# A change to a kernel

A Trainium2 kernel in Tile for eight cores. Each change is traced through the code before it is run; then its result is given, and at the end why.

## The inputs

From the reference program:

~~~python
kernel_name = 'mk_adaln_d1_jaxref_r8_d4ba2e'
~~~

The reference program's inputs, by name, type and shape, before any split over the cores:

~~~text
L0_attn_hidden_states: bfloat16 [4, 512, 256]
L0_attn_W_in: bfloat16 [3080, 256]
L0_attn_conv_w: bfloat16 [2560, 4]
L0_attn_conv_b: bfloat16 [2560]
L0_attn_A: bfloat16 [8]
L0_attn_D: bfloat16 [8]
L0_attn_dt_bias: bfloat16 [8]
L0_attn_norm_weight: bfloat16 [512]
L0_attn_W_out: bfloat16 [256, 512]
L0_ffn_factors: bfloat16 [8, 256, 256]
L0_ffn_bias: bfloat16 [256]
L0_c: bfloat16 [4, 256]
L0_wmod: bfloat16 [256, 1536]
~~~

## The kernel

This version passes the check below. Lines that stand in the diff are not repeated here, as marked.

~~~python
import numpy as np
import ml_dtypes
import concourse.bass as bass
import concourse.tile as tile
from concourse import mybir
from concourse.libnrt import PhysicalAddress, get_fabric, logical_to_physical_core_id
BF = mybir.dt.bfloat16
# ... lines 8 to 14 stand in the diff
    ab = ("core_a", "core_b")
    return {
        "L0_attn_hidden_states": (ab, None, None),
        "L0_c": (ab, None),
        "L0_attn_A": ("hbm",),
        "L0_attn_D": ("hbm",),
        "L0_attn_dt_bias": ("hbm",),
        "L0_attn_norm_weight": ("hbm",),
        "L0_attn_W_out": (None, "hbm"),
# ... lines 24 to 38 stand in the diff
    x_d = ins["L0_attn_hidden_states"]
    win = ins["L0_attn_W_in"]
    cw_d, cb_d = ins["L0_attn_conv_w"], ins["L0_attn_conv_b"]
# ... lines 42 to 411 stand in the diff
                    cc.remote_dma(gath[:, tau, r, :], fin[:, tau, :], remote_sem=cc.sems[2 + tau], pid=dst.pnc, routing_id=dst.rid, dma_engine_mask=mask)
                    if r == 0:
                        n = 0
                        for q in range(8):
# ... lines 416 to 423 stand in the diff
~~~

## The check

Each version is built for the chip and then run in the instruction-level simulator with its race detector on. The run must end, and the outputs must be finite and agree with the reference within bounds. A version can fail by a data race, a semaphore race, a deadlock, NaN or inf, wrong values, a read of memory that it has not written, or a refusal by the build. The simulator fills memory that was never written with NaN and refuses most reads of bytes that still belong to an earlier tile. Tile gives a tile its slot at its first write; tiles of one tag take their slots in the order in which the code first writes them, while other ready work may be reordered; a deadlock over slots is found when the kernel is built. The race detector takes semaphore waits and drains, with what follows from them, as order. Queue order serves between TensorE's matmuls and transposes, except in the row-tile case below; on another engine it does not order a compute instruction's write after an earlier compute instruction's read, whatever the distance. It also counts as data races, when nothing orders them, two engines on one PSUM bank and 32-partition quadrant, reads included; two matmuls from different row tiles of one tiling mode into one bank and quadrant; and two Pool instructions in which different Q7 cores both read or both write the same 16 partitions, the cores being counted from each operand's start partition. A wait on an engine's compute instruction covers its earlier compute instructions. Most reads of SBUF or PSUM bytes last written under another tensor's name are refused, padding included.

## Change 1, to the kernel above

~~~diff
--- before.py
+++ after.py
@@ -8,7 +8,7 @@
 F32 = mybir.dt.float32
 ACT = mybir.ActivationFunctionType
 ALU = mybir.AluOpType
-AX = mybir.AxisListType
+ENG = mybir.EngineType
 P = 128
 EPS = 1e-5
 def input_shard_spec():
@@ -24,15 +24,17 @@
     }
 def _mask(a, b):
     return get_fabric().get_dma_mask(a.rid, int(a.se_id), b.rid, int(b.se_id))
-def _core_table():
-    t = np.zeros((2, P, 3 * P), np.float32)
-    for h in range(2):
-        for j in range(P):
-            t[h, (h * 64 + j) % P, j] = 1.0
-        for j in range(64):
-            t[h, h * 64 + j, P + j] = 1.0
-            t[h, h * 64 + j, 2 * P + 64 + j] = 1.0
-    return t.reshape(2 * P, 3 * P).astype(ml_dtypes.bfloat16)
+def _consts():
+    i = np.arange(P)
+    t = np.zeros((P, 5 * P + 2), np.float32)
+    t[:, 0:P] = np.eye(P)
+    t[:, P : 2 * P] = i[:, None] <= i[None, :]
+    t[:, 2 * P : 3 * P] = i[:, None] > i[None, :]
+    t[:, 3 * P : 4 * P] = np.where(i[None, :] < i[:, None], -1e30, 0.0)
+    t[:, 4 * P : 5 * P] = 1.0
+    t[:64, 5 * P] = 1.0 / 64
+    t[64:, 5 * P + 1] = 1.0 / 64
+    return t.astype(ml_dtypes.bfloat16)
 def kernel(tc: tile.TileContext, ins: dict, outs: list) -> None:
     nc = tc.nc
     V, S, G, T = nc.vector, nc.scalar, nc.gpsimd, nc.tensor
@@ -42,370 +44,422 @@
     wmod = ins["L0_wmod"]
     fac = ins["L0_ffn_factors"]
     out = outs[0]
-    table = nc.inline_tensor(_core_table(), name="core_table")
+    table = nc.inline_tensor(_consts(), name="const_table")
     with (
         tc.sbuf_pool(name="sb", bufs=1) as sb,
-        tc.psum_pool(name="ps", bufs=8) as psp,
+        tc.psum_pool(name="ps", bufs=1) as psp,
         nc.allow_non_contiguous_dma(reason="small parameter loads"),
         nc.allow_low_precision(reason="bf16 operands"),
+        tc.manual_schedule(engines={ENG.PE, ENG.Activation, ENG.DVE}),
     ):
         def st(shape, dt, name):
             return sb.tile(shape, dt, name=name)
-        def ps(name, dt=F32):
-            return psp.tile([P, 512 if dt == F32 else 1024], dt, name=name, tag="ps")
+        BUFS = {"pp": 2, "cp": 3, "m": 2, "y": 1}
+        def ps(tag, name, dt=F32):
+            return psp.tile([P, 512 if dt == F32 else 1024], dt, name=name, tag=tag, bufs=BUFS[tag])
+        def mm(o, lhsT, rhs, start, stop):
+            T.matmul(o, lhsT=lhsT, rhs=rhs, start=start, stop=stop, skip_group_check=True)
+        early = tc.manual_schedule(engines={ENG.Pool, ENG.SP})
+        early.__enter__()
+        S.preload_act_table_set("natural_log_exp_and_others")
         x_sb = st([P, 4, 256], BF, "x_sb")
         xv = x_d[0].rearrange("(c p) d -> p c d", p=P)
         nc.sync.dma_start(out=x_sb[:, 0:2, :], in_=xv[:, 0:2, :])
         nc.scalar.dma_start(out=x_sb[:, 2:4, :], in_=xv[:, 2:4, :])
         c_sb = st([P, 2], BF, "c_sb")
         nc.gpsimd.dma_start(out=c_sb[:], in_=ins["L0_c"][0].rearrange("(k p) -> p k", p=P))
+        tab = st([P, 5 * P + 2], BF, "tab")
+        nc.scalar.dma_start(out=tab[:], in_=table[:, :])
+        ident, upper, lower = tab[:, 0:P], tab[:, P : 2 * P], tab[:, 2 * P : 3 * P]
+        neg, ones, blk = tab[:, 3 * P : 4 * P], tab[:, 4 * P : 5 * P], tab[:, 5 * P : 5 * P + 2]
         wm = st([P, 2, 1536], BF, "wm")
         wmv = wmod.rearrange("(k p) e -> p k e", p=P)
         nc.scalar.dma_start(out=wm[:, :, 0:512], in_=wmv[:, :, 0:512])
-        pid = nc.sync.partition_id()
-        hh = pid % 2
+        hs = nc.sync.partition_id() % 2
         w_sb = st([P, 12, 256], BF, "w_sb")
         wdt_sb = st([4, 256], BF, "wdt_sb")
-        nc.sync.dma_start(out=wdt_sb[:], in_=win[bass.ds(hh * 4 + 3072, 4), :])
-        nc.sync.dma_start(
-            out=w_sb[:, 0:2, :],
-            in_=win[bass.ds(hh * 256 + 512, 256), :].rearrange("(t p) d -> p t d", p=P),
-        )
-        nc.sync.dma_start(
-            out=w_sb[:, 2:6, :],
-            in_=win[bass.ds(hh * 512 + 1024, 512), :].rearrange("(t p) d -> p t d", p=P),
-        )
-        cw = st([P, 10, 4], BF, "cw")
-        cbias_b = st([P, 10], BF, "cbias_b")
-        for t0, n, base, step in ((0, 2, 0, 256), (2, 4, 512, 512), (6, 4, 1536, 512)):
+        nc.sync.dma_start(out=wdt_sb[:], in_=win[bass.ds(hs * 4 + 3072, 4), :])
+        for t0, n, base, step in ((0, 2, 512, 256), (2, 4, 1024, 512), (6, 4, 2048, 512), (10, 2, 0, 256)):
             nc.sync.dma_start(
-                out=cw[:, t0 : t0 + n, :],
-                in_=cw_d[bass.ds(hh * step + base, n * P), :].rearrange("(t p) k -> p t k", p=P),
+                out=w_sb[:, t0 : t0 + n, :],
+                in_=win[bass.ds(hs * step + base, n * P), :].rearrange("(t p) d -> p t d", p=P),
             )
-            nc.sync.dma_start(
-                out=cbias_b[:, t0 : t0 + n],
-                in_=cb_d[bass.ds(hh * step + base, n * P)].rearrange("(t p) -> p t", p=P),
-            )
-        nc.sync.dma_start(
-            out=w_sb[:, 6:10, :],
-            in_=win[bass.ds(hh * 512 + 2048, 512), :].rearrange("(t p) d -> p t d", p=P),
-        )
-        nc.sync.dma_start(
-            out=w_sb[:, 10:12, :],
-            in_=win[bass.ds(hh * 256, 256), :].rearrange("(t p) d -> p t d", p=P),
-        )
-        tab = st([P, 3 * P], BF, "tab")
-        nc.sync.dma_start(out=tab[:], in_=table[bass.ds(hh * P, P), :])
-        ab = st([P, 8], BF, "ab")
-        nc.gpsimd.dma_start(out=ab[:, 0:4], in_=ins["L0_attn_dt_bias"][:].partition_broadcast(P))
-        nc.gpsimd.dma_start(out=ab[:, 4:8], in_=ins["L0_attn_A"][:].partition_broadcast(P))
-        dcol_b = st([P, 2], BF, "dcol_b")
-        for h2 in range(2):
-            nc.gpsimd.dma_start(
-                out=dcol_b[h2 * 64 : h2 * 64 + 64, :],
-                in_=ins["L0_attn_D"].rearrange("(r h) -> h r", h=2)[h2].partition_broadcast(64),
-            )
-        nw_b = st([P, 2], BF, "nw_b")
-        nc.gpsimd.dma_start(out=nw_b[:], in_=ins["L0_attn_norm_weight"].rearrange("(k p) -> p k", p=P))
         wout_sb = st([P, 2, 256], BF, "wout_sb")
-        nc.scalar.dma_start(out=wout_sb[:], in_=ins["L0_attn_W_out"].rearrange("(k p) e -> p k e", p=P))
-        nc.scalar.dma_start(out=wm[:, :, 512:1536], in_=wmv[:, :, 512:1536])
-        fb = st([1, 256], BF, "fb")
-        nc.gpsimd.dma_start(out=fb[:], in_=ins["L0_ffn_bias"].rearrange("(o d) -> o d", o=1))
+        nc.sync.dma_start(out=wout_sb[:], in_=ins["L0_attn_W_out"].rearrange("(k p) e -> p k e", p=P))
+        nc.sync.dma_start(out=wm[:, :, 512:1536], in_=wmv[:, :, 512:1536])
         fac_sb = st([P, 8, 2, 256], BF, "fac_sb")
         facv = fac.rearrange("r (k p) e -> p r k e", p=P)
-        nc.scalar.dma_start(out=fac_sb[:, 0:4], in_=facv[:, 0:4])
-        nc.scalar.dma_start(out=fac_sb[:, 4:8], in_=facv[:, 4:8])
-        ident = st([P, P], BF, "ident")
-        ones = st([P, P], BF, "ones")
-        upper = st([P, P], BF, "upper")
-        lower = st([P, P], BF, "lower")
-        neg = st([P, 4, P], BF, "neg")
-        V.memset(ones[:], 1.0)
-        G.affine_select(out=ident[:], in_=ones[:], compare_op=ALU.is_equal, fill=0.0, base=0, pattern=[[-1, P]], channel_multiplier=1)
-        G.affine_select(out=upper[:], in_=ones[:], compare_op=ALU.is_ge, fill=0.0, base=0, pattern=[[1, P]], channel_multiplier=-1)
-        G.affine_select(out=lower[:], in_=ones[:], compare_op=ALU.is_gt, fill=0.0, base=0, pattern=[[-1, P]], channel_multiplier=1)
-        V.memset(neg[:], 0.0)
-        G.affine_select(out=neg[:], in_=neg[:], compare_op=ALU.is_ge, fill=-30000.0, base=0, pattern=[[0, 4], [1, P]], channel_multiplier=-1)
+        xo_sb = st([P, 2, 256], BF, "xo_sb")
+        nc.sync.dma_start(out=xo_sb[:], in_=x_d[0][bass.ds(hs * 256, 256), :].rearrange("(t p) d -> p t d", p=P))
+        for q in range(2):
+            nc.sync.dma_start(out=fac_sb[:, 4 * q : 4 * q + 4], in_=facv[:, 4 * q : 4 * q + 4])
+        pre = st([P, 10, 515], BF, "pre")
+        epsb = st([P, 1], F32, "epsb")
+        G.memset(epsb[:], EPS)
+        ab = st([P, 12], BF, "ab")
+        G.dma_start(out=ab[:, 0:4], in_=ins["L0_attn_dt_bias"][:].partition_broadcast(P))
+        G.dma_start(out=ab[:, 4:8], in_=ins["L0_attn_A"][:].partition_broadcast(P))
+        hg = nc.gpsimd.partition_id() % 2
+        cwr = st([10, 640], BF, "cwr")
+        cwv = cw_d.rearrange("(r c) k -> r (c k)", c=P)
+        cbv = cb_d.rearrange("(r c) -> r c", c=P)
+        for t0, n, base, step in ((0, 2, 0, 2), (2, 4, 4, 4), (6, 4, 12, 4)):
+            G.dma_start(out=cwr[t0 : t0 + n, 0:512], in_=cwv[bass.ds(hg * step + base, n), :])
+            G.dma_start(out=cwr[t0 : t0 + n, 512:640], in_=cbv[bass.ds(hg * step + base, n), :])
+        G.memset(pre[:, :, 0:3], 0.0)
+        G.dma_start(out=ab[:, 8:12], in_=ins["L0_attn_D"][:].partition_broadcast(P))
+        nw_b = st([P, 2], BF, "nw_b")
+        G.dma_start(out=nw_b[:], in_=ins["L0_attn_norm_weight"].rearrange("(k p) -> p k", p=P))
+        fb = st([1, 256], BF, "fb")
+        G.dma_start(out=fb[:], in_=ins["L0_ffn_bias"].rearrange("(o d) -> o d", o=1))
         mhalf = st([P, 16], F32, "mhalf")
-        V.memset(mhalf[:], -0.5)
+        G.memset(mhalf[:], -0.5)
+        def rsqrt(dst, src, name):
+            lg = st([P, src.shape[-1]], F32, name + "_lg")
+            S.activation(lg[:], src, ACT.Ln, bias=epsb[:, 0:1])
+            S.activation(dst, lg[:], ACT.Exp, scale=-0.5)
+        mv = st([P, 4, 2], F32, "ln1_mv")
+        rs1 = st([P, 4], F32, "ln1_rs")
+        st6 = st([P, 4, 6], F32, "ln1_st")
+        for g in range(2):
+            for c in (2 * g, 2 * g + 1):
+                V.bn_stats(st6[:, c, :], x_sb[:, c, :])
+            for c in (2 * g, 2 * g + 1):
+                V.bn_aggr(mv[:, c, :], st6[:, c, :])
+            rsqrt(rs1[:, 2 * g : 2 * g + 2], mv[:, 2 * g : 2 * g + 2, 1], f"ln1_{g}")
         ce = st([P, 2], F32, "ce")
         S.activation(ce[:], c_sb[:], ACT.Exp, scale=-1.0)
+        sc = st([P, 2], BF, "sc")
         V.tensor_scalar(ce[:], ce[:], 1.0, None, op0=ALU.add)
         V.reciprocal(ce[:], ce[:])
-        sc = st([P, 2], BF, "sc")
         V.tensor_tensor(sc[:], ce[:], c_sb[:], op=ALU.mult)
-        mod_ps = ps("mod_ps")
-        def mod_cols(j0, j1):
-            for j in range(j0, j1):
-                for k in range(2):
-                    T.matmul(mod_ps[:, j : j + 1], lhsT=wm[:, k, j * P : (j + 1) * P], rhs=sc[:, k : k + 1], start=(k == 0), stop=(k == 1))
-        mod_cols(0, 4)
-        ca1 = st([P, 2], F32, "ca1")
-        sa = st([P, 2], F32, "sa")
-        V.tensor_scalar(ca1[:], mod_ps[:, 2:4], 1.0, None, op0=ALU.add)
-        V.tensor_copy(sa[:], mod_ps[:, 0:2])
-        def layernorm(src_aps, n, tagname):
-            stats = st([P, n, 6], F32, tagname + "_st")
-            mv = st([P, n, 2], F32, tagname + "_mv")
-            rs = st([P, n], F32, tagname + "_rs")
-            for i in range(n):
-                V.bn_stats(stats[:, i, :], src_aps[i])
-                V.bn_aggr(mv[:, i, :], stats[:, i, :])
-            G.tensor_scalar(rs[:], mv[:, :, 1], EPS, None, op0=ALU.add)
-            G.tensor_tensor(rs[:], rs[:], mhalf[:, 0:n], op=ALU.pow)
-            return mv, rs
+        mod_ps = ps("m", "mod_ps")
+        for j in range(4):
+            for k in range(2):
+                mm(mod_ps[:, j : j + 1], wm[:, k, j * P : (j + 1) * P], sc[:, k : k + 1], k == 0, k == 1)
+        xn = st([P, 4, 256], BF, "xn")
+        xT = ps("pp", "xT", BF)
+        for c in range(4):
+            V.tensor_scalar(xn[:, c, :], x_sb[:, c, :], mv[:, c, 0:1], rs1[:, c : c + 1], op0=ALU.subtract, op1=ALU.mult)
+            for k in range(2):
+                T.transpose(xT[:, k * 512 + c * P : k * 512 + (c + 1) * P], xn[:, c, k * P : (k + 1) * P], ident)
+        msa = st([P, 4], F32, "msa")
+        V.tensor_copy(msa[:, 0:2], mod_ps[:, 0:2])
+        V.tensor_scalar(msa[:, 2:4], mod_ps[:, 2:4], 1.0, None, op0=ALU.add)
         hT = st([P, 2, 512], BF, "hT")
-        xn = st([P, 4, 256], BF, "xn")
-        for g in range(2):
-            mv, rs = layernorm([x_sb[:, 2 * g + i, :] for i in range(2)], 2, f"ln1_{g}")
-            tp = ps(f"xT{g}", BF)
-            for i in range(2):
-                c = 2 * g + i
-                V.tensor_scalar(xn[:, c, :], x_sb[:, c, :], mv[:, i, 0:1], rs[:, i : i + 1], op0=ALU.subtract, op1=ALU.mult)
-                for k in range(2):
-                    T.transpose(tp[:, k * 256 + i * P : k * 256 + (i + 1) * P], xn[:, c, k * P : (k + 1) * P], ident[:])
-            for k in range(2):
-                V.tensor_scalar(hT[:, k, g * 256 : (g + 1) * 256], tp[:, k * 256 : (k + 1) * 256], ca1[:, k : k + 1], sa[:, k : k + 1], op0=ALU.mult, op1=ALU.add)
+        V.tensor_scalar(hT[:, 0, :], xT[:, 0:512], msa[:, 2:3], msa[:, 0:1], op0=ALU.mult, op1=ALU.add)
+        S.activation(hT[:, 1, :], xT[:, 512:1024], ACT.Identity, bias=msa[:, 1:2], scale=msa[:, 3:4])
         wT = st([P, 2, 12 * P], BF, "wT")
         wdtT = st([P, 2, 4], BF, "wdtT")
-        dps = ps("dps", BF)
+        dps = ps("y", "dps", BF)
         for k in range(2):
             T.transpose(dps[:, k * 4 : k * 4 + 4], wdt_sb[:, k * P : (k + 1) * P], ident[0:4, 0:4])
         V.tensor_copy(wdtT[:], dps[:, 0:8].rearrange("p (k e) -> p k e", k=2))
-        def load_w(t0, n, eng):
-            wp = ps(f"wp{t0}", BF)
+        def load_w(t0, n, eng, tag):
+            wp = ps(tag, f"wp{t0}", BF)
             for k in range(2):
                 for i in range(n):
-                    T.transpose(wp[:, (k * n + i) * P : (k * n + i + 1) * P], w_sb[:, t0 + i, k * P : (k + 1) * P], ident[:])
+                    T.transpose(wp[:, (k * n + i) * P : (k * n + i + 1) * P], w_sb[:, t0 + i, k * P : (k + 1) * P], ident)
             src = wp[:, 0 : 2 * n * P].rearrange("p (k e) -> p k e", k=2)
             dst = wT[:, :, t0 * P : (t0 + n) * P]
-            if eng is S:
-                S.copy(dst, src)
-            else:
-                V.tensor_copy(dst, src)
-        load_w(0, 2, V)
-        load_w(2, 4, S)
-        load_w(6, 4, V)
-        load_w(10, 2, S)
-        dt_ps = ps("dt_ps")
+            (S.copy if eng is S else V.tensor_copy)(dst, src)
+        load_w(0, 2, S, "cp")
+        dt_ps = ps("m", "dt_ps")
         for c in range(4):
             for k in range(2):
-                T.matmul(dt_ps[:, c * 4 : c * 4 + 4], lhsT=hT[:, k, c * P : (c + 1) * P], rhs=wdtT[:, k, :], start=(k == 0), stop=(k == 1))
-        dtr = st([P, 16], F32, "dtr")
-        V.tensor_tensor(dtr[:].rearrange("p (c h) -> p c h", h=4), dt_ps[:, 0:16].rearrange("p (c h) -> p c h", h=4), ab[:, 0:4].unsqueeze(1).broadcast_to([P, 4, 4]), op=ALU.add)
-        dte = st([P, 16], F32, "dte")
+                mm(dt_ps[:, c * 4 : c * 4 + 4], hT[:, k, c * P : (c + 1) * P], wdtT[:, k, :], k == 0, k == 1)
+        load_w(2, 4, S, "cp")
+        dtr = st([P, 4, 4], F32, "dtr")
+        V.tensor_tensor(dtr[:], dt_ps[:, 0:16].rearrange("p (c h) -> p c h", h=4), ab[:, 0:4].unsqueeze(1).broadcast_to([P, 4, 4]), op=ALU.add)
+        dte = st([P, 4, 4], F32, "dte")
         V.scalar_tensor_tensor(dte[:], dtr[:], -1.0, dtr[:], op0=ALU.mult, op1=ALU.min)
         S.activation(dte[:], dte[:], ACT.Exp)
         S.activation(dte[:], dte[:], ACT.Ln, bias=1.0)
-        dt = st([P, 16], F32, "dt")
+        dt = st([P, 4, 4], F32, "dt")
         V.scalar_tensor_tensor(dt[:], dtr[:], 0.0, dte[:], op0=ALU.max, op1=ALU.add)
-        a_f = st([P, 16], F32, "a_f")
-        V.tensor_tensor(a_f[:].rearrange("p (c h) -> p c h", h=4), dt[:].rearrange("p (c h) -> p c h", h=4), ab[:, 4:8].unsqueeze(1).broadcast_to([P, 4, 4]), op=ALU.mult)
-        a_b = st([P, 16], BF, "a_b")
-        V.tensor_copy(a_b[:], a_f[:])
-        cs_ps = ps("cs_ps")
-        T.matmul(cs_ps[:, 0:16], lhsT=upper[:], rhs=a_b[:], start=True, stop=True)
-        T.matmul(cs_ps[:, 16:32], lhsT=lower[:], rhs=a_b[:], start=True, stop=True)
-        T.matmul(cs_ps[:, 32:48], lhsT=ones[:], rhs=a_b[:], start=True, stop=True)
-        E = st([P, 48], F32, "E")
-        S.activation(E[:], cs_ps[:, 0:48], ACT.Exp)
-        R = st([P, 4, 4, P], BF, "R")
-        L = st([P, 4, 4, P], BF, "L")
-        for h in range(4):
+        a_b = st([P, 4, 4], BF, "a_b")
+        an_b = st([P, 4, 4], BF, "an_b")
+        V.tensor_tensor(a_b[:], dt[:], ab[:, 4:8].unsqueeze(1).broadcast_to([P, 4, 4]), op=ALU.mult)
+        V.tensor_scalar(an_b[:], a_b[:], -1.0, None, op0=ALU.mult)
+        cwt = st([P, 4, 10], BF, "cwt")
+        cbias = st([P, 10], F32, "cbias")
+        def conv_cols():
+            cps = ps("y", "cps", BF)
+            for k in range(4):
+                T.transpose(cps[:, k * 10 : (k + 1) * 10], cwr[:, k : 512 : 4], ident[0:10, 0:10])
+            T.transpose(cps[:, 40:50], cwr[:, 512:640], ident[0:10, 0:10])
+            V.tensor_copy(cwt[:], cps[:, 0:40].rearrange("p (k t) -> p k t", k=4))
+            V.tensor_copy(cbias[:], cps[:, 40:50])
+        diag = st([P, 10, 4, P], BF, "diag")
+        def make_diag(t):
+            G.affine_select(
+                out=diag[:, t],
+                in_=cwt[:, :, t : t + 1].broadcast_to([P, 4, P]),
+                compare_op=ALU.is_equal, fill=0.0, base=0, pattern=[[0, 4], [-1, P]], channel_multiplier=1,
+            )
+        def in_proj(t, eng):
+            pp = ps("pp", f"pp{t}")
+            for k in range(2):
+                mm(pp[:], wT[:, k, t * P : (t + 1) * P], hT[:, k, :], k == 0, k == 1)
+            (S.copy if eng is S else V.tensor_copy)(pre[:, t, 3:515], pp[:])
+        xbc = st([P, 10, 512], BF, "xbc")
+        def conv(t):
+            cp = ps("cp", f"cp{t}")
+            for k in range(4):
+                mm(cp[:], diag[:, t, k, :], pre[:, t, k : k + 512], k == 0, k == 3)
+            S.activation(xbc[:, t, :], cp[:], ACT.Silu, bias=cbias[:, t : t + 1])
+        sz = st([P, 2, 512], BF, "sz")
+        def z_proj(r):
+            zp = ps("pp", f"zp{r}")
+            for k in range(2):
+                mm(zp[:], wT[:, k, (10 + r) * P : (11 + r) * P], hT[:, k, :], k == 0, k == 1)
+            S.activation(sz[:, r, :], zp[:], ACT.Silu)
+        ecs = st([P, 4, 384], BF, "ecs")
+        L = st([P, 4, 512], BF, "L")
+        def seg(h):
+            sg = ps("cp", f"seg{h}")
             for c in range(4):
-                V.tensor_scalar(R[:, h, c, :], upper[:], a_f[:, c * 4 + h : c * 4 + h + 1], None, op0=ALU.mult)
-            sg = ps(f"seg{h}")
-            T.matmul(sg[:], lhsT=ident[:], rhs=neg[:].rearrange("p a b -> p (a b)"), start=True, stop=False)
-            T.matmul(sg[:], lhsT=lower[:], rhs=R[:, h].rearrange("p a b -> p (a b)"), start=False, stop=True)
-            S.activation(L[:, h].rearrange("p a b -> p (a b)"), sg[:], ACT.Exp)
-        cwf = st([P, 10, 4], F32, "cwf")
-        V.tensor_copy(cwf[:], cw[:])
-        cbias = st([P, 10], F32, "cbias")
-        V.tensor_copy(cbias[:], cbias_b[:])
-        diag = st([P, 10, 4, P], BF, "diag")
-        for t in range(10):
-            for k in range(4):
-                e = G if t >= 4 else V
-                e.tensor_scalar(diag[:, t, k, :], ident[:], cwf[:, t, k : k + 1], None, op0=ALU.mult)
-        pre = st([P, 10, 515], BF, "pre")
-        G.memset(pre[:, :, 0:3], 0.0)
-        xbc = st([P, 10, 512], BF, "xbc")
-        for t in (0, 1, 2, 6, 3, 7, 4, 8, 5, 9):
-            pp = ps(f"pp{t}")
-            for k in range(2):
-                T.matmul(pp[:], lhsT=wT[:, k, t * P : (t + 1) * P], rhs=hT[:, k, :], start=(k == 0), stop=(k == 1))
-            if t >= 6:
-                S.copy(pre[:, t, 3:515], pp[:])
-            else:
-                V.tensor_copy(pre[:, t, 3:515], pp[:])
-            cp = ps(f"cp{t}")
-            for k in range(4):
-                T.matmul(cp[:], lhsT=diag[:, t, k, :], rhs=pre[:, t, k : k + 512], start=(k == 0), stop=(k == 3))
-            S.activation(xbc[:, t, :], cp[:], ACT.Silu, bias=cbias[:, t : t + 1])
-        sz = st([P, 4, 256], BF, "sz")
-        for g in range(2):
-            zp = ps(f"zp{g}")
-            for i in range(2):
-                c = 2 * g + i
-                for k in range(2):
-                    T.matmul(zp[:, i * 256 : (i + 1) * 256], lhsT=hT[:, k, c * P : (c + 1) * P], rhs=wT[:, k, 10 * P : 12 * P], start=(k == 0), stop=(k == 1))
-            S.activation(sz[:, 2 * g : 2 * g + 2, :].rearrange("p a b -> p (a b)"), zp[:], ACT.Silu)
-        mod2 = ps("mod2")
-        def mod_cols2(j, col):
-            for k in range(2):
-                T.matmul(mod2[:, col : col + 1], lhsT=wm[:, k, j * P : (j + 1) * P], rhs=sc[:, k : k + 1], start=(k == 0), stop=(k == 1))
+                mm(sg[:, c * P : (c + 1) * P], a_b[:, c, h : h + 1].broadcast_to([P, P]), upper, c == 0, c == 3)
+            S.activation(ecs[:, h, :], sg[:, P:512], ACT.Exp)
+            sg3 = sg[:].rearrange("p (c l) -> p c l", c=4)
+            mm(sg3, upper, an_b[:, :, h : h + 1].broadcast_to([P, 4, P]), False, False)
+            mm(sg3, ident, neg.unsqueeze(1).broadcast_to([P, 4, P]), False, True)
+            S.activation(L[:, h, :], sg[:], ACT.Exp)
+        E = st([P, 6, 4], F32, "E")
+        def decays():
+            cs = ps("m", "cs_ps")
+            mm(cs[:, 0:4], lower, a_b[:, 0, :], True, True)
+            mm(cs[:, 4:12], lower, a_b[:, 0:2, :], True, True)
+            mm(cs[:, 4:8], ones, a_b[:, 1, :], False, True)
+            mm(cs[:, 12:24], lower, a_b[:, 0:3, :], True, True)
+            mm(cs[:, 12:16], ones, a_b[:, 1, :], False, True)
+            mm(cs[:, 12:20].rearrange("p (a h) -> p a h", a=2), ones, a_b[:, 2:3, :].broadcast_to([P, 2, 4]), False, True)
+            S.activation(E[:].rearrange("p a h -> p (a h)"), cs[:, 0:24], ACT.Exp)
+        conv_cols()
+        for t in (0, 2, 6, 3, 7, 1, 4, 8, 5, 9):
+            make_diag(t)
+        in_proj(0, V)
+        in_proj(2, V)
+        decays()
+        seg(0)
+        load_w(6, 4, V, "cp")
+        in_proj(6, V)
+        seg(1)
+        in_proj(3, V)
+        seg(2)
+        in_proj(7, V)
+        load_w(10, 2, V, "cp")
+        seg(3)
+        S.preload_act_table_set("silu_and_others")
+        dD = st([P, 2, P], BF, "dD")
+        for h2 in range(2):
+            G.affine_select(
+                out=dD[h2 * 64 : h2 * 64 + 64, :, :],
+                in_=ab[h2 * 64 : h2 * 64 + 64, 8 + h2 : 12 : 2].unsqueeze(2).broadcast_to([64, 2, P]),
+                compare_op=ALU.is_equal, fill=0.0, base=h2 * 64, pattern=[[0, 2], [-1, P]], channel_multiplier=1,
+            )
+        xdt = st([P, 2, 4, P], BF, "xdt")
+        xdec = st([P, 2, 6, P], BF, "xdec")
+        def x_tokens(r):
+            xt = ps("m", f"xt{r}", BF)
+            for c in range(4):
+                T.transpose(xt[:, c * P : (c + 1) * P], xbc[:, r, c * P : (c + 1) * P], ident)
+            V.tensor_tensor(
+                xdt[:, r].rearrange("p c (h q) -> p c h q", h=2), xt[:, 0:512].rearrange("p (c h q) -> p c h q", c=4, h=2),
+                dt[:, :, 2 * r : 2 * r + 2].unsqueeze(3).broadcast_to([P, 4, 2, 64]), op=ALU.mult,
+            )
+            for off, n in ((0, 1), (1, 2), (3, 3)):
+                G.tensor_tensor(
+                    xdec[:, r, off : off + n].rearrange("p c (h q) -> p c h q", h=2), xdt[:, r, 0:n].rearrange("p c (h q) -> p c h q", h=2),
+                    E[:, off : off + n, 2 * r : 2 * r + 2].unsqueeze(3).broadcast_to([P, n, 2, 64]), op=ALU.mult,
+                )
+        bt = st([P, 4, 3, P], BF, "bt")
+        def b_tokens(h):
+            b_ps = ps("m", f"b_ps{h}", BF)
+            for c in range(3):
+                T.transpose(b_ps[:, c * P : (c + 1) * P], xbc[:, 2 + h, c * P : (c + 1) * P], ident)
+            V.tensor_copy(bt[:, h].rearrange("p a b -> p (a b)"), b_ps[:, 0:384])
+        M = st([P, 4, 512], BF, "M")
+        Cs = st([P, 4, 384], BF, "Cs")
+        def scores(h):
+            g_ps = ps("m", f"g_ps{h}")
+            for c in range(4):
+                mm(g_ps[:, c * P : (c + 1) * P], xbc[:, 2 + h, c * P : (c + 1) * P], xbc[:, 6 + h, c * P : (c + 1) * P], True, True)
+            G.tensor_tensor(Cs[:, h, :], xbc[:, 6 + h, P:512], ecs[:, h, :], op=ALU.mult)
+            V.tensor_tensor(M[:, h, :], g_ps[:], L[:, h, :], op=ALU.mult)
+        prev = st([P, 2, 3, P], BF, "prev")
+        def states(r):
+            sp = ps("m", f"s_ps{r}")
+            for off, n in ((0, 1), (1, 2), (3, 3)):
+                for h2 in range(2):
+                    for i in range(n):
+                        mm(sp[:, (n - 1) * P + h2 * 64 : (n - 1) * P + h2 * 64 + 64], bt[:, 2 * r + h2, i, :], xdec[:, r, off + i, h2 * 64 : h2 * 64 + 64], i == 0, i == n - 1)
+            V.tensor_copy(prev[:, r].rearrange("p c q -> p (c q)"), sp[:, 0:384])
+        yz = st([P, 2, 512], F32, "yz")
+        sq = st([P, 2, 512], BF, "sq")
+        rsb = st([P, 2, 8], BF, "rsb")
+        yn = st([P, 2, 512], BF, "yn")
+        def y_pair(r):
+            y = ps("y", f"y{r}")
+            mm(y[:], dD[:, r, :], xbc[:, r, :], True, True)
+            for h2 in range(2):
+                h = 2 * r + h2
+                lo = h2 * 64
+                for c in range(1, 4):
+                    mm(y[lo : lo + 64, c * P : (c + 1) * P], prev[:, r, c - 1, lo : lo + 64], Cs[:, h, (c - 1) * P : c * P], False, True)
+                for c in range(4):
+                    mm(y[lo : lo + 64, c * P : (c + 1) * P], xdt[:, r, c, lo : lo + 64], M[:, h, c * P : (c + 1) * P], False, True)
+            return y
+        def y_gate(r, y):
+            V.tensor_tensor(yz[:, r, :], y[:], sz[:, r, :], op=ALU.mult)
+            S.activation(sq[:, r, :], yz[:, r, :], ACT.Square)
+        def y_var(r):
+            vp = ps("m", f"var{r}")
+            for c in range(4):
+                mm(vp[:, 2 * c : 2 * c + 2], sq[:, r, c * P : (c + 1) * P], blk, True, True)
+            return vp
+        def y_bcast(r):
+            bc = ps("m", f"bc{r}")
+            for c in range(4):
+                mm(bc[:, c * P : (c + 1) * P], rsb[:, r, 2 * c : 2 * c + 2].unsqueeze(2).broadcast_to([P, 2, 64]), ident, True, True)
+            V.tensor_tensor(yn[:, r, :], yz[:, r, :], bc[:], op=ALU.mult)
+        in_proj(1, V)
+        conv(0)
+        in_proj(4, V)
+        conv(2)
+        x_tokens(0)
+        in_proj(8, V)
+        conv(6)
+        b_tokens(0)
+        in_proj(5, V)
+        conv(3)
+        scores(0)
+        in_proj(9, V)
+        conv(7)
+        b_tokens(1)
+        z_proj(0)
+        conv(1)
+        scores(1)
+        states(0)
+        conv(4)
+        y0 = y_pair(0)
+        y_gate(0, y0)
+        x_tokens(1)
+        conv(8)
+        vp0 = y_var(0)
+        rtmp = st([P, 8], F32, "rtmp")
+        V.tensor_scalar(rtmp[:], vp0[:, 0:8], EPS, None, op0=ALU.add)
+        G.tensor_tensor(rsb[:, 0, :], rtmp[:], mhalf[:, 0:8], op=ALU.pow)
+        b_tokens(2)
+        z_proj(1)
+        conv(5)
+        scores(2)
+        y_bcast(0)
+        conv(9)
+        S.preload_act_table_set("natural_log_exp_and_others")
+        b_tokens(3)
+        states(1)
+        scores(3)
+        y1 = y_pair(1)
+        mod2 = ps("pp", "mod2")
         for i, j in enumerate((4, 5, 6, 7, 8, 9)):
-            mod_cols2(j, i)
-        scb = st([P, 2, P], BF, "scb")
-        V.tensor_copy(scb[:], sc[:].unsqueeze(2).broadcast_to([P, 2, P]))
+            for k in range(2):
+                mm(mod2[:, i : i + 1], wm[:, k, j * P : (j + 1) * P], sc[:, k : k + 1], k == 0, k == 1)
         for k in range(2):
-            T.matmul(mod2[:, 256:512], lhsT=scb[:, k, :], rhs=wm[:, k, 1280:1536], start=(k == 0), stop=(k == 1))
-        sbv = st([P, 2], F32, "sbv")
+            mm(mod2[:, 256:512], sc[:, k : k + 1].broadcast_to([P, P]), wm[:, k, 1280:1536], k == 0, k == 1)
+        mods = st([P, 6], F32, "mods")
+        V.tensor_copy(mods[:], mod2[:, 0:6])
+        gbm = st([P, 256], F32, "gbm")
+        V.tensor_copy(gbm[:], mod2[:, 256:512])
+        sbv = mods[:, 2:4]
         cb1 = st([P, 2], F32, "cb1")
-        V.tensor_copy(sbv[:], mod2[:, 2:4])
-        V.tensor_scalar(cb1[:], mod2[:, 4:6], 1.0, None, op0=ALU.add)
-        def half_gate(src, n, name):
-            g = st([P, n], F32, name + "_g")
+        V.tensor_scalar(cb1[:], mods[:, 4:6], 1.0, None, op0=ALU.add)
+        def half_gate(g, n, name):
             m = st([P, n], F32, name + "_m")
             s = st([P, n], F32, name + "_s")
             o = st([P, n], F32, name + "_o")
-            V.tensor_copy(g[:], src)
-            V.scalar_tensor_tensor(m[:], g[:], -1.0, g[:], op0=ALU.mult, op1=ALU.max)
-            V.tensor_scalar(s[:], g[:], 0.0, 0.5, op0=ALU.is_ge, op1=ALU.subtract)
+            V.scalar_tensor_tensor(m[:], g, -1.0, g, op0=ALU.mult, op1=ALU.max)
+            V.tensor_scalar(s[:], g, 0.0, 0.5, op0=ALU.is_ge, op1=ALU.subtract)
             V.scalar_tensor_tensor(o[:], m[:], 0.25, s[:], op0=ALU.max, op1=ALU.mult)
             return o
-        ga = half_gate(mod2[:, 0:2], 2, "ga")
-        gb = half_gate(mod2[:, 256:512], 256, "gb")
+        ga = half_gate(mods[:, 0:2], 2, "ga")
+        gb = half_gate(gbm[:], 256, "gb")
         gbias = st([1, 256], BF, "gbias")
         V.scalar_tensor_tensor(gbias[:], gb[0:1, :], 2.0, fb[:], op0=ALU.mult, op1=ALU.mult)
         for k in range(2):
             V.tensor_scalar(wout_sb[:, k, :], wout_sb[:, k, :], ga[:, k : k + 1], 2.0, op0=ALU.mult, op1=ALU.mult)
         nwf = st([P, 2], F32, "nwf")
         V.tensor_copy(nwf[:], nw_b[:])
-        wo_ps = ps("wo_ps", BF)
+        wo_ps = ps("m", "wo_ps", BF)
         woT = st([P, 2, 256], BF, "woT")
         for r in range(2):
             for k in range(2):
-                T.transpose(wo_ps[:, r * 256 + k * P : r * 256 + (k + 1) * P], wout_sb[:, k, r * P : (r + 1) * P], ident[:])
+                T.transpose(wo_ps[:, r * 256 + k * P : r * 256 + (k + 1) * P], wout_sb[:, k, r * P : (r + 1) * P], ident)
             V.tensor_scalar(woT[:, r, :], wo_ps[:, r * 256 : (r + 1) * 256], nwf[:, r : r + 1], None, op0=ALU.mult)
-        f_ps = ps("f_ps")
-        for r in range(8):
-            T.matmul(f_ps[:], lhsT=ident[:], rhs=fac_sb[:, r].rearrange("p a b -> p (a b)"), start=(r == 0), stop=(r == 7))
+        y_gate(1, y1)
+        vp1 = y_var(1)
+        rsqrt(rsb[:, 1, :], vp1[:, 0:8], "gn1")
+        y_bcast(1)
+        f_ps = ps("pp", "f_ps")
         fT = st([P, 2, 256], BF, "fT")
-        for k in range(2):
-            V.scalar_tensor_tensor(fT[:, k, :], f_ps[:, k * 256 : (k + 1) * 256], 2.0 * 8.0 ** -0.5, gb[:], op0=ALU.mult, op1=ALU.mult)
-        dcol = st([P, 2], F32, "dcol")
-        V.tensor_copy(dcol[:], dcol_b[:])
-        dD = st([P, 2, P], BF, "dD")
-        for r in range(2):
-            G.tensor_scalar(dD[:, r, :], ident[:], dcol[:, r : r + 1], None, op0=ALU.mult)
-        xt_ps = ps("xt_ps", BF)
-        for c in range(4):
-            for r in range(2):
-                T.transpose(xt_ps[:, c * 256 + r * P : c * 256 + (r + 1) * P], xbc[:, r, c * P : (c + 1) * P], ident[:])
-        xdt = st([P, 4, 4, 64], BF, "xdt")
-        xdec = st([P, 3, 4, 64], BF, "xdec")
-        V.tensor_tensor(xdt[:].rearrange("p c h q -> p (c h) q"), xt_ps[:].rearrange("p (a q) -> p a q", q=64), dt[:].unsqueeze(2).broadcast_to([P, 16, 64]), op=ALU.mult)
-        G.tensor_tensor(xdec[:].rearrange("p c h q -> p (c h) q"), xdt[:, 0:3].rearrange("p c h q -> p (c h) q"), E[:, 16:28].unsqueeze(2).broadcast_to([P, 12, 64]), op=ALU.mult)
-        M = st([P, 4, 4, P], BF, "M")
-        bt = st([P, 4, 3, P], BF, "bt")
-        for h in range(4):
-            g_ps = ps(f"g_ps{h}")
-            for c in range(4):
-                T.matmul(g_ps[:, c * P : (c + 1) * P], lhsT=xbc[:, 2 + h, c * P : (c + 1) * P], rhs=xbc[:, 6 + h, c * P : (c + 1) * P], start=True, stop=True)
-            V.tensor_tensor(M[:, h].rearrange("p a b -> p (a b)"), g_ps[:], L[:, h].rearrange("p a b -> p (a b)"), op=ALU.mult)
-            b_ps = ps(f"b_ps{h}", BF)
-            for c in range(3):
-                T.transpose(b_ps[:, c * P : (c + 1) * P], xbc[:, 2 + h, c * P : (c + 1) * P], ident[:])
-            S.copy(bt[:, h].rearrange("p a b -> p (a b)"), b_ps[:, 0:384])
-        s_ps = [ps("s_ps0"), ps("s_ps1")]
-        def s_view(c):
-            return s_ps[c // 2][:, (c % 2) * 256 : (c % 2) * 256 + 256]
-        for c in range(3):
-            for h in range(4):
-                T.matmul(s_view(c)[:, h * 64 : (h + 1) * 64], lhsT=bt[:, h, c, :], rhs=xdec[:, c, h, :], start=True, stop=True)
-        prev = st([P, 3, 4, 64], BF, "prev")
-        run = st([P, 3, 256], F32, "run")
-        V.tensor_copy(run[:, 0, :], s_view(0))
-        for c in (1, 2):
-            V.tensor_tensor(run[:, c, :].rearrange("p (h q) -> p h q", q=64), run[:, c - 1, :].rearrange("p (h q) -> p h q", q=64), E[:, 32 + c * 4 : 36 + c * 4].unsqueeze(2).broadcast_to([P, 4, 64]), op=ALU.mult)
-            V.tensor_tensor(run[:, c, :], run[:, c, :], s_view(c), op=ALU.add)
-        V.tensor_copy(prev[:].rearrange("p c h q -> p c (h q)"), run[:])
+        gath = st([P, 2, 8, 256], BF, "gath")
+        G.memset(gath[:].bitcast(F32), 0.0)
+        early.__exit__(None, None, None)
+        ht = nc.tensor.partition_id() % 2
         groups = [list(range(8))]
         land = st([P, 2, 256], BF, "land")
-        gath = st([P, 2, 8, 256], BF, "gath")
-        G.memset(gath[:], 0.0)
         send = st([P, 2, 256], BF, "send")
         fin = st([P, 2, 256], BF, "fin")
+        ov = out.rearrange("b (h t p) d -> t p (b h) d", h=2, t=2)
         with tc.collective(replica_groups=groups, shared_outs=[land[:], gath[:]], sems=4) as cc:
             for tau in range(2):
-                yown = st([P, 2, P], BF, f"yown{tau}")
-                ypeer = st([P, 2, P], BF, f"ypeer{tau}")
-                for i in range(2):
-                    c = 2 * tau + i
-                    yd = ps(f"yd{c}")
-                    for r in range(2):
-                        T.matmul(yd[:, r * P : (r + 1) * P], lhsT=xbc[:, r, c * P : (c + 1) * P], rhs=dD[:, r, :], start=True, stop=True, skip_group_check=True)
-                        for h in (2 * r, 2 * r + 1):
-                            T.matmul(yd[:, h * 64 : (h + 1) * 64], lhsT=M[:, h, c, :], rhs=xdt[:, c, h, :], start=False, stop=True, skip_group_check=True)
-                    y = st([P, 256], F32, f"y{c}")
-                    if c > 0:
-                        for h in range(4):
-                            T.matmul(yd[:, 256 + h * 64 : 256 + (h + 1) * 64], lhsT=xbc[:, 6 + h, c * P : (c + 1) * P], rhs=prev[:, c - 1, h, :], start=True, stop=True, skip_group_check=True)
-                        V.tensor_tensor(y[:].rearrange("p (h q) -> p h q", q=64), yd[:, 256:512].rearrange("p (h q) -> p h q", q=64), E[:, c * 4 : c * 4 + 4].unsqueeze(2).broadcast_to([P, 4, 64]), op=ALU.mult)
-                        V.tensor_tensor(y[:], y[:], yd[:, 0:256], op=ALU.add)
-                        V.tensor_tensor(y[:], y[:], sz[:, c, :], op=ALU.mult)
-                    else:
-                        V.tensor_tensor(y[:], yd[:, 0:256], sz[:, c, :], op=ALU.mult)
-                    sq = st([P, 256], F32, f"sq{c}")
-                    S.activation(sq[:], y[:], ACT.Square)
-                    ss = st([P, 4], F32, f"ss{c}")
-                    V.tensor_reduce(ss[:], sq[:].rearrange("p (h q) -> p h q", q=64), axis=AX.X, op=ALU.add)
-                    G.tensor_scalar(ss[:], ss[:], 1.0 / 64, EPS, op0=ALU.mult, op1=ALU.add)
-                    G.tensor_tensor(ss[:], ss[:], mhalf[:, 0:4], op=ALU.pow)
-                    yn = st([P, 256], BF, f"yn{c}")
-                    V.tensor_tensor(yn[:].rearrange("p (h q) -> p h q", q=64), y[:].rearrange("p (h q) -> p h q", q=64), ss[:].unsqueeze(2).broadcast_to([P, 4, 64]), op=ALU.mult)
-                    yt_ps = ps(f"yt{c}", BF)
-                    for r in range(2):
-                        T.transpose(yt_ps[:, r * P : (r + 1) * P], yn[:, r * P : (r + 1) * P], tab[:, 0:P])
-                    src = yt_ps[:, 0:256].rearrange("p (r o l) -> p r o l", r=2, o=2)
-                    V.tensor_copy(ypeer[:, :, i * 64 : i * 64 + 64], src[:, :, 1, :])
-                    S.copy(yown[:, :, i * 64 : i * 64 + 64], src[:, :, 0, :])
-                pp_ps = ps(f"peer{tau}")
+                pp_ps = ps("cp", f"peer{tau}")
                 for r in range(2):
-                    T.matmul(pp_ps[:, 0:256], lhsT=ypeer[:, r, :], rhs=woT[:, r, :], start=(r == 0), stop=(r == 1))
+                    mm(pp_ps[:, 0:256], yn[:, r, bass.ds((1 - ht) * 256 + tau * P, P)], woT[:, r, :], r == 0, r == 1)
                 V.tensor_copy(send[:, tau, :], pp_ps[:, 0:256])
-                for arm in tc.SwitchCoreId([mybir.EngineType.Pool], n=128):
+                for arm in tc.SwitchCoreId([ENG.Pool], n=128):
                     r = arm.logical % 8
                     dst = PhysicalAddress.from_phys(logical_to_physical_core_id(arm.logical - r + (r ^ 1), arm.node_id_4))
                     mask = _mask(arm.pa, dst)
                     cc.remote_dma(land[:, tau, :], send[:, tau, :], remote_sem=cc.sems[tau], pid=dst.pnc, routing_id=dst.rid, dma_engine_mask=mask)
+            o_all = []
+            for tau in range(2):
+                o_ps = ps("cp", f"o_ps{tau}")
+                mm(o_ps[:, 0:256], ident, xo_sb[:, tau, :], True, False)
+                for r in range(2):
+                    mm(o_ps[:, 0:256], yn[:, r, bass.ds(ht * 256 + tau * P, P)], woT[:, r, :], False, False)
+                o_all.append(o_ps)
+            for r in range(8):
+                mm(f_ps[:], ident, fac_sb[:, r].rearrange("p a b -> p (a b)"), r == 0, r == 7)
+            for k in range(2):
+                V.scalar_tensor_tensor(fT[:, k, :], f_ps[:, k * 256 : (k + 1) * 256], 2.0 * 8.0 ** -0.5, gb[:], op0=ALU.mult, op1=ALU.mult)
+            for tau in range(2):
                 cc.wait_inc(cc.sems[tau], 16, acquire=[land[:, tau, :]])
-                o_ps = ps(f"o_ps{tau}")
-                o = o_ps[:, 0:256]
-                for i in range(2):
-                    T.matmul(o, lhsT=tab[:, P * (1 + i) : P * (2 + i)], rhs=x_sb[:, 2 * tau + i, :], start=(i == 0), stop=False)
-                for r in range(2):
-                    T.matmul(o, lhsT=yown[:, r, :], rhs=woT[:, r, :], start=False, stop=False)
-                T.matmul(o, lhsT=ident[:], rhs=land[:, tau, :], start=False, stop=True)
-                mv, rs = layernorm([o], 1, f"ln2_{tau}")
+            for tau in range(2):
+                o = o_all[tau][:, 0:256]
+                mm(o, ident, land[:, tau, :], False, True)
+                s6 = st([P, 6], F32, f"ln2s{tau}")
+                mv2 = st([P, 2], F32, f"ln2m{tau}")
+                rs = st([P, 1], F32, f"ln2r{tau}")
+                V.bn_stats(s6[:], o)
+                V.bn_aggr(mv2[:], s6[:])
+                rsqrt(rs[:], mv2[:, 1:2], f"ln2_{tau}")
                 xn2 = st([P, 256], BF, f"xn2_{tau}")
-                V.tensor_scalar(xn2[:], o, mv[:, 0, 0:1], rs[:, 0:1], op0=ALU.subtract, op1=ALU.mult)
+                V.tensor_scalar(xn2[:], o, mv2[:, 0:1], rs[:, 0:1], op0=ALU.subtract, op1=ALU.mult)
                 x1 = st([P, 256], F32, f"x1_{tau}")
                 S.copy(x1[:], o)
-                t2 = ps(f"t2_{tau}", BF)
+                t2 = ps("m", f"t2_{tau}", BF)
                 h2 = st([P, 2, P], BF, f"h2_{tau}")
-                f2 = ps(f"f2_{tau}")
+                f2 = ps("pp", f"f2_{tau}")
                 for k in range(2):
-                    T.transpose(t2[:, k * P : (k + 1) * P], xn2[:, k * P : (k + 1) * P], ident[:])
+                    T.transpose(t2[:, k * P : (k + 1) * P], xn2[:, k * P : (k + 1) * P], ident)
+                V.tensor_scalar(h2[:, 0, :], t2[:, 0:P], cb1[:, 0:1], sbv[:, 0:1], op0=ALU.mult, op1=ALU.add)
+                S.activation(h2[:, 1, :], t2[:, P : 2 * P], ACT.Identity, bias=sbv[:, 1:2], scale=cb1[:, 1:2])
+                mm(f2[:, 0:256], ones[0:1, :], gbias[:], True, False)
                 for k in range(2):
-                    V.tensor_scalar(h2[:, k, :], t2[:, k * P : (k + 1) * P], cb1[:, k : k + 1], sbv[:, k : k + 1], op0=ALU.mult, op1=ALU.add)
-                T.matmul(f2[:, 0:256], lhsT=ones[0:1, :], rhs=gbias[:], start=True, stop=False)
-                for k in range(2):
-                    T.matmul(f2[:, 0:256], lhsT=h2[:, k, :], rhs=fT[:, k, :], start=False, stop=(k == 1))
+                    mm(f2[:, 0:256], h2[:, k, :], fT[:, k, :], False, k == 1)
                 V.tensor_tensor(fin[:, tau, :], f2[:, 0:256], x1[:], op=ALU.add)
-                for arm in tc.SwitchCoreId([mybir.EngineType.Pool], n=128):
+                for arm in tc.SwitchCoreId([ENG.Pool], n=128):
                     r = arm.logical % 8
                     dst = PhysicalAddress.from_phys(logical_to_physical_core_id(arm.logical - r, arm.node_id_4))
                     mask = _mask(arm.pa, dst)
@@ -416,8 +470,5 @@
                             src = PhysicalAddress.from_phys(logical_to_physical_core_id(arm.logical + q, arm.node_id_4))
                             n += bin(_mask(src, arm.pa)).count("1")
                         cc.wait_inc(cc.sems[2 + tau], n, acquire=[gath[:, tau]])
-                for i in range(2):
-                    ov = out.rearrange("b (c h l) d -> c l b h d", h=2, l=64)
-                    src = gath[i * 64 : i * 64 + 64, tau].rearrange("p (b h) d -> p b h d", h=2)
-                    for h in range(2):
-                        (nc.sync, nc.scalar)[h].dma_start(out=ov[2 * tau + i][:, :, h, :], in_=src[:, :, h, :])
+                for h in range(2):
+                    (nc.sync, nc.scalar)[h].dma_start(out=ov[tau][:, 4 * h : 4 * h + 4, :], in_=gath[:, tau, 4 * h : 4 * h + 4, :])
~~~

### Trace

1. Hunks in order.
 - `AX` becomes `ENG`.
 - `_core_table` becomes `_consts`, [128, 642]: identity, upper, lower, -1e30 mask, ones, and two 1/64 columns.
 - The body enters `tc.manual_schedule` for PE, ACT and DVE, and for Pool and SP until `early.__exit__`. PSUM tags become pp 2, cp 3, m 2, y 1.
 - Loads change: `cwr` [10, 640], `ab` [128, 12], `xo_sb`. LN1 uses Ln and Exp.
 - Conv diagonals and `dD` come from `G.affine_select`. The segment sums, decays, states and y are rewritten with channels on partitions.
 - Both peer sends now precede both waits. Output rows follow (h t p).

2. PSUM tags. 2+3+2+1 = 8 tiles of one 2 KiB bank each, which is all eight.
 - Could a tile be needed after its slot is due? For m the writes go mod_ps, dt_ps, cs_ps, xt0, b_ps0, g_ps0, and so on. Each is read before the second-next one is written; var0 is read by `rtmp` before b_ps2.
 - For cp at the end: peer0, peer1, o_ps0, o_ps1. Three slots hold both o tiles, since peer0 is copied to `send` first.
 - For pp: zp1, mod2, f_ps, f2_0, f2_1. mod2 is copied out before f_ps starts.
 - For y: dps, cps, y0, y1. `y_gate(0, y0)` reads y0 before `y_pair(1)`. There is no slot cycle in program order.

3. Producers before readers in the hand order.
 - `in_proj` 0,2,6,3,7 precede conv 0,2,6,3,7; 1,4,8,5,9 each precede their conv. `load_w(6, ...)` precedes `in_proj(6)`, and `load_w(10, ...)` precedes `z_proj(0)`.
 - scores(0) needs xbc 2 and 6, scores(1) needs 3 and 7, scores(2) needs 4 and 8, scores(3) needs 5 and 9; all exist by then. states(0) needs bt 0 and 1 and xdec 0, all written. `pre[:, :, 0:3]` is zeroed by Pool.

4. Accumulation bits. `seg`: start only at c = 0 clears the whole bank; c = 1..3 find clear bits and overwrite.
 - After ACT reads columns 128..511, the next two matmuls add -cs[j] and the mask, giving cs[l]-cs[j], or about -1e30 where l < j. Exp gives 0 there.
 - `decays`: does the start at `cs[:, 12:24]` spoil columns 4..11? The Trainium skill's PSUM page says a starting matmul clears bits, not data, and nothing accumulates into 4..11 afterwards.
 - E is then a0 alone; a0+a1 and a1; a0+a1+a2, a1+a2 and a2, which `x_tokens` consumes at offsets 0, 1 and 3.

5. `y_pair`. The dD matmul starts all 128 × 512, then the 64-row outputs add at partitions 0 or 64, all with K = 128. These are column tiles, not different row tiles, so queue order serves.
 - `y_var` yields [tokens, 2] means per chunk, and `y_bcast` returns them to channels. The values match the old norm up to bf16 rounding.

6. Two engines read one bank in `hT` (xT by V and S) and in `h2` (t2 by V and S). Both reads are of one tile, and Tile serialises same-bank pairs of different engines within a tensor.

7. Token halves. Core h keeps tokens h·256 + tau·128 + p, sends offset (1-ht)·256, and adds `xo_sb` from hs·256.
 - `out` is viewed as t, p, (b h), d: strides of 131072 for b and 65536 for h merge, and core r = 2b + h. Semaphores 0 and 1 each count 16; both sends come before either wait, and neither send depends on a wait.

8. `cwr`: row bases 0, 4, 12 and steps 2, 4, 4 in units of 128 equal the old 0, 512, 1536 and 256, 512, 512. Column c·4+k, taken as `cwr[:, k : 512 : 4]`, is tap k. Transposes write 10 columns at offsets 0, 10, 20, 30 and 40: even counts, word-aligned.

9. Pool neighbours. `make_diag` runs ten times on 128 partitions: Q7 core 4 serves 64..79, through core 7 on 112..127. Then comes
 `out=dD[h2 * 64 : h2 * 64 + 64, :, :]`, `in_=ab[h2 * 64 : h2 * 64 + 64, 8 + h2 : 12 : 2]...`.
 - For h2 = 0 both operands start at partition 0: cores 0..3 on 0..63, as in `make_diag`.
 - For h2 = 1 both start at 64. Cores counted from the start partition are 0..3 on 64..127. Core 0 writes 64..79, which core 4 writes in `make_diag(9)`, and reads 64..79 of `ab` where core 4 reads `cwt`.

10. Does anything order the two? The second `dD` select waits on the `ab` DMA, long issued; `dD` has a fresh slot. It reads nothing that Pool compute produced, so no data dependency asks for a wait on a Pool instruction.
 - The intervening h2 = 0 select likewise reads only `ab`. The Trainium skill's GPSIMD page says consecutive Pool instructions are no barrier between cores.
 - Is disjoint memory an excuse? The check counts two reads of the same 16 partitions as well, so it goes by partitions and cores, not bytes.

11. The following side: `x_tokens(0)` issues `G.tensor_tensor` on `xdec` over 128 partitions after waiting for V's `xdt`. That chain runs through conv(0), which needs diag 0, not `dD`. The first reader of `dD` is `y_pair(0)`, later. So that pair is unordered too.
 - In the old text every Pool compute operand started at partition 0; its half-partition D load was a DMA.

12. Operand legality elsewhere: no Pool operand is in PSUM; `rtmp` leaves PSUM through V before the Pool `pow`. Step-0 stationary operands lie within the weight-load step range. How the builder treats `rhs` a_b[:, 0:2, :] against a flat output is not shown.

13. Weighing. Layout, sums, slots and semaphores close. What remains is the partition-64 `affine_select` on Pool beside full-width Pool work with no wait between them. A wait inserted by the builder would remove it, but no printed line gives one. The forecast is a data race between Q7 cores at the second `dD` select.

Verdict before the run: it fails with a data race (chance of passing: 36 in 100).

### Result

The version was refused by the build.

~~~text
AssertionError: matmul: the stationary operand (lhsT) lowers to [[16, 128], [1, 2], [0, 64]], which must be a [K, M] pattern with exactly one free dimension (got 3 dims including the partition dim); slice or rearrange lhsT so its free dims merge (the compiler back end: "RHS AP can only have one free dimension")
~~~

## Trying a fix

The message refuses a stationary operand of three dimensions. Its row step of 16 is that of `rsb`, [128, 2, 8]. `[1, 2], [0, 64]` is `rsb[:, r, 2 * c : 2 * c + 2].unsqueeze(2).broadcast_to([P, 2, 64])` in `y_bcast`, added by the change. Steps 1 and 0 cannot merge, and rearranging the view does not help. A repair must supply 128 stored columns: `V` expands the eight values into `rse`, whose slice merges. The other broadcast stationary operands, of `a_b` and `sc`, have one free dimension. Steps 9 to 11 found a second fault, unreached by the build: the Pool select at partition 64 uses cores 0 to 3 on partitions 64 to 127. `V` can gather the D columns in halves, leaving one full-width select.

~~~diff
--- before.py
+++ after.py
@@ -253,10 +253,12 @@
         S.preload_act_table_set("silu_and_others")
         dD = st([P, 2, P], BF, "dD")
+        dcol = st([P, 2], BF, "dcol")
         for h2 in range(2):
-            G.affine_select(
-                out=dD[h2 * 64 : h2 * 64 + 64, :, :],
-                in_=ab[h2 * 64 : h2 * 64 + 64, 8 + h2 : 12 : 2].unsqueeze(2).broadcast_to([64, 2, P]),
-                compare_op=ALU.is_equal, fill=0.0, base=h2 * 64, pattern=[[0, 2], [-1, P]], channel_multiplier=1,
-            )
+            V.tensor_copy(dcol[h2 * 64 : h2 * 64 + 64, :], ab[h2 * 64 : h2 * 64 + 64, 8 + h2 : 12 : 2])
+        G.affine_select(
+            out=dD[:],
+            in_=dcol[:].unsqueeze(2).broadcast_to([P, 2, P]),
+            compare_op=ALU.is_equal, fill=0.0, base=0, pattern=[[0, 2], [-1, P]], channel_multiplier=1,
+        )
         xdt = st([P, 2, 4, P], BF, "xdt")
         xdec = st([P, 2, 6, P], BF, "xdec")
@@ -300,4 +302,5 @@
         rsb = st([P, 2, 8], BF, "rsb")
         yn = st([P, 2, 512], BF, "yn")
+        rse = st([P, 2, 8, 64], BF, "rse")
         def y_pair(r):
             y = ps("y", f"y{r}")
@@ -320,7 +323,8 @@
             return vp
         def y_bcast(r):
+            V.tensor_copy(rse[:, r], rsb[:, r, :].unsqueeze(2).broadcast_to([P, 8, 64]))
             bc = ps("m", f"bc{r}")
             for c in range(4):
-                mm(bc[:, c * P : (c + 1) * P], rsb[:, r, 2 * c : 2 * c + 2].unsqueeze(2).broadcast_to([P, 2, 64]), ident, True, True)
+                mm(bc[:, c * P : (c + 1) * P], rse[:, r, 2 * c : 2 * c + 2, :].rearrange("p a b -> p (a b)"), ident, True, True)
             V.tensor_tensor(yn[:, r, :], yz[:, r, :], bc[:], op=ALU.mult)
         in_proj(1, V)
~~~

The slice of `rse` has 128 adjacent elements, so the stationary operand has one free dimension. Two small tiles add 2080 bytes per partition with padding, and no PSUM tile is added. The D copies on `V` need only the DMA into `ab`, so they close no cycle, and every Pool compute operand starts at partition 0. The code after the first `y_bcast` was never built, so a later refusal, a race in the sends or wrong values may still show. Passing is somewhat likelier than not. Chance of passing: 58 in 100.

The patched version passed the check.

The pass confirms that the expanded `rse` operand builds; it was not run on a chip. The patch cures the fault, giving up the direct broadcast for one `V` copy per pair. "A repair must supply 128 stored columns" is false: one column repeated by step 0 also has one free dimension, as in `seg`. "Found a second fault" goes too far: the patched version changed both places at once, so its pass does not show that the `dD` hunk was needed.

## Why change 1 failed

Two free dimensions with counts above 1 merge only if the outer step equals the inner step times the inner count. For the slice in `y_bcast` that would need 1 = 0 × 64. The rule that the stationary operand has exactly one free dimension comes from the message. Before the change no stationary operand was a broadcast: the norm used a stored `yn`, scaled on `V` by a broadcast of `ss`.

On a chip. The build refuses this version, so no program exists and nothing reaches a chip.

The trace in hindsight. Step 12 went wrong. It said "Step-0 stationary operands lie within the weight-load step range", testing the step and never counting dimensions, so step 13 was wrong to count the layout as closed. Step 5 checked only the values of `y_bcast`. Writing the operand as step and count pairs would have shown two free dimensions that cannot merge.

Steps 9 to 11 and 13 forecast a Pool race at the second `dD` select. The build stopped first, and the patched version replaced the two selects by one of full width, so its pass does not bear that forecast out. Steps 10 and 11 took the lack of a data dependency for the lack of any order, while step 13 conceded that a wait from the builder could supply one. Counting cores from the start partition is right, but that does not show that nothing ordered this pair. Step 1 overstated the rewrite: of the quantities it lists, only y has channels on partitions; the segment sums and decays have tokens there, and the states have the state dimension.

To carry over. When a change feeds a broadcast view to a matmul as lhsT, write its step and count pairs after slicing and confirm that the free dimensions merge into one; a two-column slice repeated by step 0 does not.
